# A change to a kernel

A Trainium2 kernel in raw Bass. Each change is traced through the code before it is run; then its result is given, and at the end why.

## The inputs

From the reference program:

~~~python
kernel_name = 'mk_adj_resnorm_d1_adj_256_233329'
_drawn_inputs = setup_inputs
def setup_inputs(seed: int = 0):
    np.random.seed(seed)
    _w = jnp.asarray
    def _rec_inputs():
        import jax
        import jax.numpy as jnp
        _gk = jax.random.key(seed)
        x = -0.0005207 + 1.001 * jax.random.normal(jax.random.fold_in(_gk, 1), (8, 2048, 256), jnp.float32)
        _a = jax.random.bernoulli(jax.random.fold_in(_gk, 2), 0.0078125, (8, 2048, 2048))
        _a = jnp.logical_or(_a, jnp.swapaxes(_a, -1, -2))
        _a = jnp.logical_or(_a, jnp.eye(2048, dtype=bool))
        _af = _a.astype(jnp.float32)
        _af = _af * jax.random.uniform(jax.random.fold_in(_gk, 3), (8, 2048, 2048), jnp.float32, 0.05, 1)
        adj = _af
        return x, adj
    x, adj = _rec_inputs()
    def _L0_gnn_setup():
        import math
        import jax, jax.numpy as jnp
        import numpy as np
        HIDDEN = 256
        HEADS = 8
        HEAD_DIM = HIDDEN // HEADS
        key = jax.random.key(seed)
        ks = jax.random.split(key, 8)
        b, n = (2, 4096)
        node_state = jax.random.normal(ks[0], (b, n, HIDDEN), dtype=jnp.float32)
        adjacency = jax.random.uniform(ks[1], (b, n, n), dtype=jnp.float32)
        s = 1.0 / math.sqrt(HIDDEN)
        Wq = jax.random.uniform(ks[2], (HIDDEN, HIDDEN), jnp.float32, -s, s)
        Wk = jax.random.uniform(ks[3], (HIDDEN, HIDDEN), jnp.float32, -s, s)
        Wv = jax.random.uniform(ks[4], (HIDDEN, HIDDEN), jnp.float32, -s, s)
        Wo = jax.random.uniform(ks[5], (HIDDEN, HIDDEN), jnp.float32, -s, s)
        bo = jax.random.uniform(ks[6], (HIDDEN,), jnp.float32, -s, s)
        return {'node_state': node_state, 'adjacency': adjacency, 'Wq': Wq, 'Wk': Wk, 'Wv': Wv, 'Wo': Wo, 'bo': bo}
    _L0_gnn_all = _L0_gnn_setup()
    _L0_gnn_in = {k: v for k, v in _L0_gnn_all.items() if k in ('Wq', 'Wk', 'Wv', 'Wo', 'bo', )}
    del _L0_gnn_all
    return {
        "x": x,
        "adj": adj,
        "L0_gnn_Wq": _L0_gnn_in["Wq"],
        "L0_gnn_Wk": _L0_gnn_in["Wk"],
        "L0_gnn_Wv": _L0_gnn_in["Wv"],
        "L0_gnn_Wo": _L0_gnn_in["Wo"],
        "L0_gnn_bo": _L0_gnn_in["bo"],
    }
def setup_inputs(seed=0):
    import zlib
    import numpy as np
    out = dict(_drawn_inputs(seed))
    spreads = {}
    factors = {}
    for name, (base, spread) in spreads.items():
        noise = np.random.default_rng([zlib.crc32(name.encode()), seed]).standard_normal(out[name].shape)
        drawn = base * np.exp(spread * noise) if base else spread * noise
        out[name] = jnp.asarray(drawn.astype(out[name].dtype))
    for name, factor in factors.items():
        out[name] = (out[name] * factor).astype(out[name].dtype)
    return out
~~~

## The kernel

This version passes the check below. Parts that the changes do not touch are left out, as marked.

~~~python
from contextlib import ExitStack
import concourse.bass as bass
from concourse import mybir
P = 128
F32 = mybir.dt.float32
F16 = mybir.dt.float16
ALU = mybir.AluOpType
ACT = mybir.ActivationFunctionType
AX_X = mybir.AxisListType.X
B, N, D, H = 8, 2048, 256, 8
HD = D // H
QC = 512
NC = N // QC
QT = QC // P
KT = N // P
HG = H // 4
NPASS = NC * HG
NU = NPASS * KT
DT = D // P
SCALE = float(HD) ** -0.5
ADJ_EPS = 1e-6
LN_EPS = 1e-5
X_UP, W_UP = 16.0, 64.0
DOWN = 1.0 / (X_UP * W_UP)
KROWS = 3 * HD
SROWS = KROWS + 2
RB = 4
LB = 2
NW = KT // 2
NBLK = NPASS * 2 * NW
VW = HD + 1
MAXP = QT * (N // 512)
MAX_AT = 11
PROJ_AT = 12
NORM_AT = (4, 6, 8, 12)
LEAD = 16
def block_of(i):
    j, r = divmod(i, 2 * NW)
    s, w = divmod(r, NW)
    return j, s, w
def on_vector(i, x):
    return i % 2 == 1 and x >= 2
def exp_place(i, x):
    return 6 - x if i % 2 else x + 1
# ... lines 45 to 64 left out
    more, piece = divmod((g * KT + u + 2) // 4, KT // 2)
# ... lines 66 to 68 left out
def has_max_t(j, u, last):
    return u == MAX_AT and not (last and j == NPASS - 1)
def score_items(i, order, last):
    return [] if last and i >= NBLK else [("s", i, x) for x in order]
# ... lines 73 to 80 left out
def tail_items():
    return [("proj", NC - 1, t) for t in range(QT)]
def prologue_ring_items():
    return score_items(0, (0, 1, 2, 3), False) + score_items(1, (2, 1, 0, 3), False)
RING = 3
def ring_items(items):
    return [item for item in items if item[0] not in ("max", "pvd")]
def body_items(first, last):
    return ring_items([item for i in range(NBLK) for item in block_items(i, first, last)])
def body_ring(first, last):
    start = (len(body_items(False, False)) - len(body_items(first, False))) % RING
    used = body_items(first, last)
    if last:
        used += tail_items()
    return {item: (start + n) % RING for n, item in enumerate(used)}
def prologue_ring():
    start = body_ring(True, False)[("s", LB, 0)]
    used = prologue_ring_items()
    return {item: (start + n - len(used)) % RING for n, item in enumerate(used)}
# ... lines 100 to 105 left out
def attention_layer(nc, x, adj, wq, wk, wv, wo, bo, out):
    ctx = ExitStack()
    with ctx:
        def sb(name, shape, dt):
            return ctx.enter_context(nc.sbuf_tensor(name, shape, dt))
        def sem(name):
            return ctx.enter_context(nc.semaphore(name))
        parts = nc.dram_tensor("qk_parts", [2, B * P, NC * 4 * QC], F16, kind="Internal").ap()
        HI, LO = range(2)
        v_rows = nc.dram_tensor("v_rows", [B * P, KT * D], F32, kind="Internal").ap()
        xb_rows = nc.dram_tensor("xb_rows", [B * NC * P, QT * D], F32, kind="Internal").ap()
        rscr = nc.dram_tensor("rscr", [2, 2, QC], F32, kind="Internal").ap()
# ... lines 118 to 123 left out
        adjT = sb("adjT", [P, 2, KT, QC], F32)
        adj_nat = sb("adj_nat", [P, 2, 2, QC], F32)
# ... lines 126 to 130 left out
        pw = sb("pw", [P, RB, 4, QC], F32)
# ... lines 132 to 145 left out
        flat = adjT[:, :, :, :].rearrange("p a k q -> p (a k q)")
        W = QT * D
        x_in = flat[:, 0:2 * W].rearrange("p (s t d) -> p s t d", s=2, t=QT)
        xh = flat[:, 2 * W:3 * W].bitcast(F16).rearrange("p (s k q) -> p s k q", s=2, k=DT)
        xl = flat[:, 3 * W:4 * W].bitcast(F16).rearrange("p (s k q) -> p s k q", s=2, k=DT)
        v_st = flat[:, 4 * W:6 * W].rearrange("p (s t d) -> p s t d", s=2, t=QT)
        hi_st = flat[:, 6 * W:8 * W].bitcast(F16).rearrange("p (s f q) -> p s f q", s=2, f=4)
        lo_st = flat[:, 8 * W:10 * W].bitcast(F16).rearrange("p (s f q) -> p s f q", s=2, f=4)
        w_in = flat[:, 10 * W:12 * W].rearrange("p (w o d) -> p w o d", w=4, o=DT)
        xb_st = pw[:, 0:2, :, :].rearrange("p s x q -> p (s x q)")[:, 0:2 * W].rearrange("p (s t d) -> p s t d", s=2, t=QT)
        wh, wl = (flat[:, at * W:at * W + 3 * DT * D // 2].bitcast(F16).rearrange("p (w k d) -> p w k d", w=3, k=DT)
                  for at in (12, 14))
        ps = ctx.enter_context(nc.psum_tensor("ps", [P, 8, 512], F32))
        pvd = ps[:, RING, :]
        mx_ps = ps[:, 4:8, :]
        def prologue_mx(n):
            return ps[:, 4 * (n % 2):4 * (n % 2) + 4, :]
# ... lines 163 to 165 left out
        x_ready = [sem("x_ready0"), sem("x_ready1")]
        xT_ps = sem("xT_ps"); xh_done = sem("xh_done"); xl_done = sem("xl_done")
        qk_ps = sem("qk_ps"); hi_done = sem("hi_done"); lo_done = sem("lo_done")
        v_ps = sem("v_ps"); v_done = sem("v_done")
        hi_stored = [sem("hi_stored0"), sem("hi_stored1")]
        lo_stored = [sem("lo_stored0"), sem("lo_stored1")]
        v_stored = [sem("v_stored0"), sem("v_stored1")]
# ... lines 173 to 192 left out
        xb_done = sem("xb_done"); xb_stored = [sem("xb_stored0"), sem("xb_stored1")]
# ... lines 194 to 198 left out
        NCH = B * NC
        block = ctx.enter_context(nc.Block())
        def batches(engine, body):
            with engine.Fori(0, B - 1) as b:
                body(b, False)
            body(B - 1, True)
        def attention_batches(engine, body):
            body(0, True, False)
            with engine.Fori(1, B - 1) as b:
                body(b, False, False)
            body(B - 1, False, True)
        def chunk_rows(n):
            return bass.ds(n * QC, QC)
# ... lines 212 to 221 left out
        def _(sp):
# ... lines 223 to 227 left out
            def load_x(n, s):
                sp.dma_start(x_in[:, s], x_rows[chunk_rows(n), :].rearrange("(t p) d -> p t d", p=P)
                             ).then_inc(x_ready[s], 16)
            def k_cols(part, b, rows, count, g):
                return parts[part, bass.ds(b * P + rows, count), :].rearrange("d (c f q) -> d c f q", f=4, q=QC)[:, :, 2 + g, :]
            def load_k(b, g, row):
                for h in range(4):
                    sp.dma_start(kmain[row * HD:(row + 1) * HD, g, h].rearrange("d (c q) -> d c q", q=QC),
                                 k_cols((HI, HI, LO)[row], b, h * HD, HD, g)).then_inc(k_ready[g], 16)
            def load_kn(b, g, r):
                sp.dma_start(knat[:, g, r].rearrange("d (c q) -> d c q", q=QC), k_cols((HI, LO)[r], b, 0, P, g)
                             ).then_inc(kn_ready[g], 16)
            def q_cols(part, b, k):
                at = ((k % NPASS) // HG * 4 + k % HG) * QC
                return parts[part, bass.ds(b * P + k // NPASS * P, P), at:at + QC]
            def load_q(b, k):
                for row, part in ((0, HI), (1, LO), (2, HI)):
                    sp.dma_start(qst[row * HD:(row + 1) * HD, k % 2],
                                 q_cols(part, b, k).rearrange("(h d) t -> d h t", d=HD)
                                 ).then_inc(q_ready[k % 2], 16)
            def load_qn(b, k):
                for r, part in ((0, HI), (1, LO)):
                    sp.dma_start(qnat[:, k % 2, r], q_cols(part, b, k)).then_inc(qn_ready[k % 2], 16)
            def load_v(b, g, h):
                cols = v_rows[bass.ds(b * P, P), :].rearrange("p (k d) -> p k d", d=D)[:, :, g * P + h * HD:g * P + (h + 1) * HD]
                sp.dma_start(vmain[:, g, :, h, 0:HD], cols
                             ).then_inc(v_ready[g], 16)
            def load_adj(c, piece):
                for kt in (2 * piece, 2 * piece + 1):
                    blocks = adj_rows[chunk_rows(c), kt * P:(kt + 1) * P].rearrange("(j r) (i c) -> i r j c", r=32, i=4)
                    for i in range(4):
                        sp.dma_start(adj_nat[i * 32:(i + 1) * 32, piece % 2, kt % 2].rearrange("r (j c) -> r j c", c=32),
                                     blocks[i]).then_inc(adj_in[piece % 2], 16)
            def place_maxima(b, j):
                sp.wait_ge(maxt_cp, NPASS * b + j + 1)
                for i in range(4):
                    sp.dma_start(qst[KROWS:SROWS, j % 2].rearrange("r h (t q) -> r (h t) q", t=QT)[:, :, i * 32:(i + 1) * 32],
                                 mrow[i * 32:(i + 1) * 32, :]).then_inc(mrow_in[j % 2], 16)
            def store(b, c):
                sp.wait_ge(ln_done, LEAD + NC * b + c + 1)
                sp.dma_start(out_rows[chunk_rows(NC * b + c), :].rearrange("(t p) d -> p t d", p=P), y[:, :, :]
                             ).then_inc(out_done, 16)
            load_x(0, 0)
            load_x(1, 1)
            def project_batch(b, last):
                if last:
                    for s in range(2):
                        sp.wait_ge(hi_stored[s], LEAD + 16 * NC // 2)
                        sp.wait_ge(lo_stored[s], LEAD + 16 * NC // 2)
                        sp.wait_ge(v_stored[s], LEAD + 16 * NC // 2)
                    sp.wait_ge(v_ones, 1)
                for c in range(NC):
                    n, s = b * NC + c, c % 2
                    if not (last and c >= NC - 2):
                        sp.wait_ge(xb_done, n + 1)
                        load_x(n + 2, s)
                    if last and c == 1:
                        for r in range(2):
                            load_kn(0, 0, r)
                        load_qn(0, 0)
                        load_adj(0, 0)
                    if last and c == 2:
                        load_adj(0, 1)
                        for r in range(2):
                            load_kn(0, 1, r)
                        load_qn(0, 1)
                        load_q(0, 0)
                    sp.wait_ge(lo_done, LEAD + 4 * (n + 1))
                    for which, st, stored in ((0, hi_st, hi_stored), (1, lo_st, lo_stored)):
                        sp.dma_start(parts[which, bass.ds(b * P, P), c * 4 * QC:(c + 1) * 4 * QC],
                                     st[:, s].rearrange("p f q -> p (f q)")).then_inc(stored[s], 16)
                    sp.wait_ge(v_done, LEAD + n + 1)
                    sp.dma_start(v_rows[bass.ds(b * P, P), c * QT * D:(c + 1) * QT * D],
                                 v_st[:, s].rearrange("p t d -> p (t d)")
                                 ).then_inc(v_stored[s], 16)
                    sp.wait_ge(xb_done, n + 1)
                    sp.dma_start(xb_rows[bass.ds(n * P, P), :], xb_st[:, s].rearrange("p t d -> p (t d)")
                                 ).then_inc(xb_stored[s], 16)
            batches(sp, project_batch)
            for row in range(3):
                load_k(0, 0, row)
            for s in range(2):
                sp.wait_ge(hi_stored[s], LEAD + 16 * B * NC // 2)
                sp.wait_ge(lo_stored[s], LEAD + 16 * B * NC // 2)
                sp.wait_ge(v_stored[s], LEAD + 16 * B * NC // 2)
                sp.wait_ge(xb_stored[s], LEAD + 16 * B * NC // 2)
            for piece in range(2, KT // 2 + 2):
                sp.wait_ge(adjt_cp, 2 * piece - 2)
                load_adj(piece // (KT // 2), piece % (KT // 2))
                if piece < 6:
                    load_v(0, 0, piece - 2)
            place_maxima(0, 0)
            def raw_out(b, j, s):
                c, g = divmod(j, HG)
                sp.wait_ge(evac, LEAD + 2 * (NPASS * b + j) + s + 1)
                sp.wait_ge(y_done, LEAD + QT * (NC * b + c - 1))
                for h in range(2):
                    sp.dma_start(rin[h * 64:(h + 1) * 64, s], pvd_s[h * 64 + HD:h * 64 + VW, s]
                                 ).then_inc(raw_in[s], 16)
                for h in range(2):
                    row = (2 * s + h) * HD
                    sp.dma_start(attnT[row:row + HD, c % 2, g], pvd_s[h * 64:h * 64 + HD, s]
                                 ).then_inc(raw_in[s], 16)
            def rcp_out(b, j, s):
                J = NPASS * b + j
# ... lines 333 to 402 left out
        def _(pe):
# ... lines 404 to 407 left out
            for w in range(4):
                for k in range(DT):
                    for o in range(DT):
                        mm = nc.tensor.transpose(ps[:, w, k * D + o * P:k * D + (o + 1) * P],
                                                 w_in[:, w, o, k * P:(k + 1) * P], ident[:, :])
                mm.then_inc(wT_ps, 1)
            pe.wait_ge(wh_done, 4)
            pe.wait_ge(wl_done, 3)
            def transpose_x(n, s, loads):
                pe.wait_ge(x_ready[s], 16 * loads)
                for k in range(DT):
                    for t in range(QT):
                        mm = nc.tensor.transpose(ps[:, k, t * P:(t + 1) * P],
                                                 x_in[:, s, t, k * P:(k + 1) * P], ident[:, :])
                    mm.then_inc(xT_ps, 1)
            def product(out, left, right):
                pairs = ((0, 0), (0, 1), (1, 0))
                for i, (l, r) in enumerate(pairs):
                    for k in range(DT):
                        mm = nc.tensor.matmul(out, left[l][k], right[r][k], start=(i == 0 and k == 0),
                                              stop=(i == len(pairs) - 1 and k == DT - 1))
                return mm
            def project_batch(b, last):
                for c in range(NC):
                    n, s = b * NC + c, c % 2
                    x_parts = [[part[:, s, k, :] for k in range(DT)] for part in (xh, xl)]
                    pe.wait_ge(xl_done, DT * (n + 1))
                    for f in range(4):
                        pe.wait_ge(lo_done, LEAD + 4 * n - 3 + f)
                        w_parts = [[part[:, f // 2, k, (f % 2) * P:(f % 2 + 1) * P] for k in range(DT)]
                                   for part in (wh, wl)]
                        product(ps[:, 2 + f, :], w_parts, x_parts).then_inc(qk_ps, 1)
                    if not (last and c == NC - 1):
                        transpose_x(n + 1, (c + 1) % 2, b * (NC // 2) + (c + 1) // 2 + 1)
                    pe.wait_ge(v_done, LEAD + n)
                    w_parts = [[part[:, 2, k, :] for k in range(DT)] for part in (wh, wl)]
                    for t in range(QT):
                        tile = [[x[:, t * P:(t + 1) * P] for x in part] for part in x_parts]
                        mm = product(ps[:, 6 + t // 2, (t % 2) * D:(t % 2 + 1) * D], tile, w_parts)
                    mm.then_inc(v_ps, 1)
            transpose_x(0, 0, 1)
            batches(pe, project_batch)
            pe.wait_ge(xl_done, DT * B * NC)
            pe.wait_ge(lo_done, LEAD + 4 * B * NC)
            pe.wait_ge(v_done, LEAD + B * NC)
            pe.wait_ge(k_ones, 1)
            def max_group(b, k, p, banks):
                J, g = NPASS * b + k, k % HG
                t, kc = divmod(p, N // 512)
                if p == 0:
                    pe.wait_ge(qn_ready[k % 2], 32 * (NPASS // 2 * b + k // 2 + 1))
                    if k % NPASS < HG:
                        pe.wait_ge(kn_ready[g], 32 * (b + 1 + k // NPASS))
                pairs = ((0, 0), (0, 1), (1, 0))
                for i, (l, r) in enumerate(pairs):
                    for h in range(4):
                        rows = slice(h * HD, (h + 1) * HD)
                        mm = nc.tensor.matmul(banks[:, h, :], qnat[rows, k % 2, l, t * P:(t + 1) * P],
                                              knat[rows, g, r, kc * 512:(kc + 1) * 512],
                                              start=(i == 0), stop=(i == len(pairs) - 1))
                mm.then_inc(max_mm, 1)
            def score(b, i, x, bank):
                j, s, w = block_of(i)
                g, kt, h = j % HG, 2 * w + x // 2, 2 * s + x % 2
                if s == 0 and w == 0 and x == 0:
                    pe.wait_ge(mrow_in[j % 2], 64 * (NPASS // 2 * b + j // 2 + 1))
                    pe.wait_ge(q_ready[j % 2], 48 * (NPASS // 2 * b + j // 2 + 1))
                    if j % NPASS < HG:
                        pe.wait_ge(k_ready[g], 192 * (b + 1 + j // NPASS))
                for half in range(2):
                    keys = slice(kt * P + half * 64, kt * P + half * 64 + 64)
                    mm = nc.tensor.matmul(bank[half * 64:half * 64 + 64, :], kmain[:, g, h, keys],
                                          qst[:, j % 2, h, :], start=True, stop=True)
                mm.then_inc(st_a if on_vector(i, x) else st_b, 1)
            def ring_item(item, bank, b):
                kind, k = item[0], item[1]
                if kind == "s":
                    score(b, k, item[2], bank)
                else:
                    t = item[2]
                    if t == 0:
                        pe.wait_ge(attn_done, LEAD + HG * (NC * b + k + 1))
                    for g in range(HG):
                        mm = nc.tensor.matmul(bank[:, 0:D], attnT[:, k % 2, g, t * P:(t + 1) * P], woT[:, g, :],
                                              start=(g == 0), stop=(g == HG - 1))
                    mm.then_inc(proj_mm, 1)
            def ring_run(item, held, banks, b):
                bank = banks[item]
                if bank in held:
                    s, value = consumed(held[bank], b)
                    pe.wait_ge(s, value)
                ring_item(item, ps[:, bank, :], b)
                held[bank] = item
            units = [(0, p) for p in range(MAXP)] + [(1, p) for p in range(2 * NW - MAX_AT)]
            for n, (k, p) in enumerate(units):
                if n >= 2:
                    pe.wait_ge(max_red, n - 1)
                max_group(0, k, p, prologue_mx(n))
            pe.wait_ge(max_red, len(units))
# ... lines 507 to 543 left out
        def _(act):
# ... lines 545 to 550 left out
            def x_high(n, s):
                for k in range(DT):
                    act.wait_ge(xT_ps, DT * n + k + 1)
                    if k == 0:
                        act.wait_ge(v_ps, LEAD + n - 1)
                    nc.scalar.activation(xh[:, s, k, :], ps[:, k, :], ACT.Copy, scale=X_UP).then_inc(xh_done, 1)
            def project_batch(b, last):
                for c in range(NC):
                    n, s = b * NC + c, c % 2
                    act.wait_ge(hi_stored[s], LEAD + 16 * (b * (NC // 2) + c // 2))
                    for f in range(4):
                        act.wait_ge(qk_ps, 4 * n + f + 1)
                        nc.scalar.activation(hi_st[:, s, f, :], ps[:, 2 + f, :], ACT.Copy, scale=DOWN
                                             ).then_inc(hi_done, 1)
                    if not (last and c == NC - 1):
                        x_high(n + 1, (c + 1) % 2)
            x_high(0, 0)
            batches(act, project_batch)
            act.wait_ge(v_ps, LEAD + B * NC)
            for s in range(2):
                act.wait_ge(hi_stored[s], LEAD + 16 * B * NC // 2)
                act.wait_ge(lo_stored[s], LEAD + 16 * B * NC // 2)
                act.wait_ge(v_stored[s], LEAD + 16 * B * NC // 2)
                act.wait_ge(xb_stored[s], LEAD + 16 * B * NC // 2)
            def add_eps(b, cc, piece):
                act.wait_ge(adj_in[piece % 2], 128 * ((NC * b + cc) * (KT // 4) + piece // 2 + 1))
                part = adj_nat[:, piece % 2].rearrange("p k q -> p (k q)")
                nc.scalar.activation(part, part, ACT.Copy, bias=ADJ_EPS).then_inc(eps_done, 1)
            def split_maxima(b, k):
                J = NPASS * b + k
                act.wait_ge(m_ready, J + 1)
                if not isinstance(b, int) or b > 0 or k > 0:
                    act.wait_ge(maxt_cp, J)
                nc.scalar.activation(mparts[:, 0, :], m16[:, :, 0], ACT.Copy, scale=-1.0).then_inc(mhi, 1)
                act.wait_ge(mhi, J + 1)
                nc.scalar.activation(m16[:, :, 1], mparts[:, 0, :], ACT.Copy).then_inc(mhi_back, 1)
            def exponent(item, bank, b):
                i, x = item[1], item[2]
                half = NBLK // 2 * b + i // 2
                if on_vector(i, x):
                    act.wait_ge(st_a, 2 * half + x - 1)
                    nc.scalar.activation(bank, bank, ACT.Exp, scale=SCALE).then_inc(exp_a, 1)
                else:
                    if x == i % 2:
                        act.wait_ge(pv_done, NBLK * b + i + 1)
                    act.wait_ge(st_b, 6 * half + exp_place(i, x))
                    nc.scalar.activation(pw[:, i % RB, x, :], bank, ACT.Exp, scale=SCALE).then_inc(exp_b, 1)
            def normalize(b, c, t):
                if t == 0:
                    act.wait_ge(nmean_done, LEAD + NC * b + c + 1)
                norm = nc.scalar.activation(y[:, t, :], y[:, t, :], ACT.Identity,
                                            scale=rstd[:, t:t + 1], bias=nmean[:, t:t + 1])
                if t == QT - 1:
                    norm.then_inc(ln_done, 1)
            for piece in range(KT // 2 + 1):
                add_eps(0, piece // (KT // 2), piece % (KT // 2))
            split_maxima(0, 0)
# ... lines 608 to 610 left out
            def attend_batch(b, first, last):
                banks = body_ring(first, last)
                for i in range(NBLK):
                    j, s, w = block_of(i)
                    c, g, u = j // HG, j % HG, NW * s + w
                    if has_max_t(j, u, last):
                        split_maxima(b, j + 1)
                    for item in block_items(i, first, last):
                        if item[0] == "s":
                            exponent(item, ps[:, banks[item], :], b)
                    piece = adj_eps(j, u, last)
                    if piece:
                        add_eps(b, *piece)
                    if g == 1 and u in NORM_AT and not (first and c == 0):
                        normalize(b, c - 1, NORM_AT.index(u))
                if last:
                    for t in range(QT):
                        normalize(b, NC - 1, t)
            attention_batches(act, attend_batch)
        @block.vector
        def _(dve):
# ... lines 632 to 638 left out
            def x_low(n, s):
                dve.wait_ge(v_ps, LEAD + n - 1)
                for k in range(DT):
                    dve.wait_ge(xh_done, DT * n + k + 1)
                    nc.vector.scalar_tensor_tensor(xl[:, s, k, :], ps[:, k, :], X_UP, xh[:, s, k, :],
                                                   ALU.mult, ALU.subtract).then_inc(xl_done, 1)
            def project_batch(b, last):
                for c in range(NC):
                    n, s = b * NC + c, c % 2
                    stored = b * (NC // 2) + c // 2
                    dve.wait_ge(lo_stored[s], LEAD + 16 * stored)
                    for f in range(4):
                        dve.wait_ge(hi_done, 4 * n + f + 1)
                        nc.vector.scalar_tensor_tensor(lo_st[:, s, f, :], ps[:, 2 + f, :], DOWN, hi_st[:, s, f, :],
                                                       ALU.mult, ALU.subtract).then_inc(lo_done, 1)
                    if not (last and c == NC - 1):
                        x_low(n + 1, (c + 1) % 2)
                    dve.wait_ge(v_stored[s], LEAD + 16 * stored)
                    dve.wait_ge(v_ps, LEAD + n + 1)
                    nc.vector.tensor_scalar(v_st[:, s].rearrange("p t d -> p (t d)"),
                                            ps[:, 6:8, :].rearrange("p a q -> p (a q)"), DOWN, None, ALU.mult
                                            ).then_inc(v_done, 1)
            x_low(0, 0)
            batches(dve, project_batch)
            def weights_a(b, i, x, bank):
                j, s, w = block_of(i)
                c, g = divmod(j, HG)
                if g == 0 and s == 0:
                    dve.wait_ge(adjt_cp, (NC * b + c) * KT + 2 * w + 2)
                dve.wait_ge(pv_done, NBLK * b + i + 1)
                dve.wait_ge(exp_a, NBLK * b + i + x - 2)
                nc.vector.tensor_tensor(pw[:, i % RB, x, :], bank, adjT[:, c % 2, 2 * w + 1, :], ALU.mult
                                        ).then_inc(mul_a, 1)
            def turn_adj(b, cc, kt):
                dve.wait_ge(eps_done, (NC * b + cc) * (KT // 2) + kt // 2 + 1)
                if kt == 0 and cc > 0:
                    dve.wait_ge(mul_a, LEAD + NBLK * b + 2 * HG * NW * (cc - 1))
                    dve.wait_ge(mul_b, LEAD + NBLK * b + 2 * HG * NW * (cc - 1))
                nc.vector.transpose(adjT[:, cc % 2, kt, :], adj_nat[:, kt // 2 % 2, kt % 2, :]).then_inc(adjt_cp, 1)
            def max_out(b, k, p, banks):
                J = NPASS * b + k
                t, kc = divmod(p, N // 512)
                dve.wait_ge(max_mm, J * MAXP + p + 1)
                nc.vector.tensor_reduce(mpart[:, k % 2, :, t, kc], banks, AX_X, ALU.max).then_inc(max_red, 1)
                if p == MAXP - 1:
                    dve.wait_ge(max_red, (J + 1) * MAXP)
                    nc.vector.tensor_reduce(m16[:, :, 0], mpart[:, k % 2].rearrange("p h t k -> p (h t) k"),
                                            AX_X, ALU.max).then_inc(m_ready, 1)
            def turn_maxima(b, k):
                J = NPASS * b + k
                dve.wait_ge(mhi_back, J + 1)
                with nc.allow_low_precision(reason="the low half of a value, from two addends"):
                    nc.vector.tensor_reduce(mparts[:, 1, :], m16[:, :, :], AX_X, ALU.add, negate=True).then_inc(mlo, 1)
                dve.wait_ge(mlo, J + 1)
                if not isinstance(b, int) or b > 0 or k > 0:
                    dve.wait_ge(mrow_in[(k - 1) % 2], 64 * (NPASS // 2 * b + (k - 1) // 2 + 1))
                nc.vector.transpose(mrow[:, :], mparts[:, :, :].rearrange("p r n -> p (r n)")).then_inc(maxt_cp, 1)
# ... lines 696 to 699 left out
            def reciprocal_out(b, j, s):
                J = NPASS * b + j
# ... lines 702 to 705 left out
            def ring_out(item, bank, b):
                kind, k = item[0], item[1]
                J = NPASS * b + k
                C = NC * b + k
                if kind == "proj":
# ... lines 711 to 713 left out
                    dve.wait_ge(proj_mm, QT * C + t + 1)
                    nc.vector.tensor_tensor(y[:, t, :], bank[:, 0:D], y[:, t, :], ALU.add).then_inc(y_done, 1)
                    dve.wait_ge(y_done, LEAD + QT * C + t + 1)
                    nc.vector.bn_stats(stats[:, t, :], y[:, t, :]).then_inc(st_done, 1)
            def aggregate(b, c, t):
                nc.vector.bn_aggr(mv[:, t, :], stats[:, t, :]).then_inc(var_done, 1)
            units = [(0, p) for p in range(MAXP)] + [(1, p) for p in range(2 * NW - MAX_AT)]
            for n, (k, p) in enumerate(units):
                max_out(0, k, p, prologue_mx(n))
                if n < KT:
                    turn_adj(0, 0, n)
            turn_maxima(0, 0)
# ... lines 726 to 769 left out
        def _(pool):
# ... lines 771 to 816 left out
            def norm_scalars(b, c):
                C = NC * b + c
# ... lines 819 to 830 left out
            def attend_batch(b, first, last):
                for i in range(NBLK):
                    j, s, w = block_of(i)
                    c, g, u = j // HG, j % HG, NW * s + w
                    if not (last and i + LB >= NBLK):
                        weights_b(b, i + LB)
                    if u == 7 and not (first and j == 0):
                        attn_scale(*((b, j - 1) if j else (b - 1, NPASS - 1)))
                    if g == 1 and u == 1 and not (first and c == 0):
                        norm_scalars(b, c - 1)
                if last:
                    attn_scale(b, NPASS - 1)
                    norm_scalars(b, NC - 1)
            attention_batches(pool, attend_batch)
_INS = ["x", "adj", "L0_gnn_Wq", "L0_gnn_Wk", "L0_gnn_Wv", "L0_gnn_Wo", "L0_gnn_bo"]
def kernel(**inputs):
# ... lines 847 to 852 left out
    for name in _INS:
        a = _np.ascontiguousarray(inputs[name])
        arrays[f"in_{name}"] = a
        args.append(nc.dram_tensor(f"in_{name}", a.shape, _mybir.dt.from_np(a.dtype), kind="ExternalInput").ap())
    out = nc.dram_tensor("out", (B, N, D), F32, kind="ExternalOutput")
# ... lines 858 to 861 left out
~~~

## The check

Each version is built for the chip and then run in the instruction-level simulator with its race detector on. The run must end, and the outputs must be finite and agree with the reference within bounds. A version can fail by a data race, a semaphore race, a deadlock, NaN or inf, wrong values, a read of memory that it has not written, or a refusal by the build. The simulator fills memory that was never written with NaN and refuses most reads of bytes that still belong to an earlier tile. The race detector takes semaphore waits and drains, with what follows from them, as order. Queue order serves between TensorE's matmuls and transposes, except in the row-tile case below; on another engine it does not order a compute instruction's write after an earlier compute instruction's read, whatever the distance. It also counts as data races, when nothing orders them, two engines on one PSUM bank and 32-partition quadrant, reads included; two matmuls from different row tiles of one tiling mode into one bank and quadrant; and two Pool instructions in which different Q7 cores both read or both write the same 16 partitions, the cores being counted from each operand's start partition. A wait on an engine's compute instruction covers its earlier compute instructions. Most reads of SBUF or PSUM bytes last written under another tensor's name are refused, padding included.

## Change 1, to the kernel above

~~~diff
--- before.py
+++ after.py
@@ -34,6 +34,12 @@
 PROJ_AT = 12
 NORM_AT = (4, 6, 8, 12)
 LEAD = 16
+NCH = B * NC
+PIECES = KT // 2
+EPS_CH = 1
+TURN_CH = 2
+KN_CH = 6
+MAX_CH = PIECES + TURN_CH
 def block_of(i):
     j, r = divmod(i, 2 * NW)
     s, w = divmod(r, NW)
@@ -66,6 +72,13 @@
     if last and c + 1 + more >= NC:
         return None
     return c + 1 + more, piece
+def early_unit(n):
+    m = n - MAX_CH
+    if not 0 <= m < MAXP + 2 * NW - MAX_AT:
+        return None
+    return divmod(m, MAXP)
+SPLIT_CH = MAX_CH + MAXP
+PLACE_CH = SPLIT_CH + 2
 def has_max_t(j, u, last):
     return u == MAX_AT and not (last and j == NPASS - 1)
 def score_items(i, order, last):
@@ -143,23 +156,22 @@
         mv = sb("mv", [P, QT, 2], F32)
         rstd = sb("rstd", [P, QT], F32)
         nmean = sb("nmean", [P, QT], F32)
-        flat = adjT[:, :, :, :].rearrange("p a k q -> p (a k q)")
         W = QT * D
+        flat = adjT[:, 1].rearrange("p k q -> p (k q)")
         x_in = flat[:, 0:2 * W].rearrange("p (s t d) -> p s t d", s=2, t=QT)
         xh = flat[:, 2 * W:3 * W].bitcast(F16).rearrange("p (s k q) -> p s k q", s=2, k=DT)
         xl = flat[:, 3 * W:4 * W].bitcast(F16).rearrange("p (s k q) -> p s k q", s=2, k=DT)
-        v_st = flat[:, 4 * W:6 * W].rearrange("p (s t d) -> p s t d", s=2, t=QT)
-        hi_st = flat[:, 6 * W:8 * W].bitcast(F16).rearrange("p (s f q) -> p s f q", s=2, f=4)
-        lo_st = flat[:, 8 * W:10 * W].bitcast(F16).rearrange("p (s f q) -> p s f q", s=2, f=4)
-        w_in = flat[:, 10 * W:12 * W].rearrange("p (w o d) -> p w o d", w=4, o=DT)
-        xb_st = pw[:, 0:2, :, :].rearrange("p s x q -> p (s x q)")[:, 0:2 * W].rearrange("p (s t d) -> p s t d", s=2, t=QT)
-        wh, wl = (flat[:, at * W:at * W + 3 * DT * D // 2].bitcast(F16).rearrange("p (w k d) -> p w k d", w=3, k=DT)
-                  for at in (12, 14))
+        hi_st = flat[:, 4 * W:6 * W].bitcast(F16).rearrange("p (s f q) -> p s f q", s=2, f=4)
+        lo_st = flat[:, 6 * W:8 * W].bitcast(F16).rearrange("p (s f q) -> p s f q", s=2, f=4)
+        flat_pw = pw[:, :, :, :].rearrange("p r x q -> p (r x q)")
+        wh, wl = (flat_pw[:, at * W:at * W + 3 * DT * D // 2].bitcast(F16).rearrange("p (w k d) -> p w k d", w=3, k=DT)
+                  for at in (0, 2))
+        w_in = flat_pw[:, 4 * W:6 * W].rearrange("p (w o d) -> p w o d", w=4, o=DT)
+        v_st = flat_pw[:, 4 * W:6 * W].rearrange("p (s t d) -> p s t d", s=2, t=QT)
+        xb_st = flat_pw[:, 6 * W:8 * W].rearrange("p (s t d) -> p s t d", s=2, t=QT)
         ps = ctx.enter_context(nc.psum_tensor("ps", [P, 8, 512], F32))
         pvd = ps[:, RING, :]
         mx_ps = ps[:, 4:8, :]
-        def prologue_mx(n):
-            return ps[:, 4 * (n % 2):4 * (n % 2) + 4, :]
         w_ready = sem("w_ready"); bo_ready = sem("bo_ready")
         const_ready = sem("const_ready"); ident_zero = sem("ident_zero"); k_ones = sem("k_ones")
         wT_ps = sem("wT_ps"); wh_done = sem("wh_done"); wl_done = sem("wl_done")
@@ -196,12 +208,14 @@
         x_rows = x.rearrange("b n d -> (b n) d")
         adj_rows = adj.rearrange("b q k -> (b q) k")
         out_rows = out.rearrange("b n d -> (b n) d")
-        NCH = B * NC
         block = ctx.enter_context(nc.Block())
         def batches(engine, body):
             with engine.Fori(0, B - 1) as b:
                 body(b, False)
             body(B - 1, True)
+        def chunks(body):
+            for n in range(NCH):
+                body(n)
         def attention_batches(engine, body):
             body(0, True, False)
             with engine.Fori(1, B - 1) as b:
@@ -269,54 +283,55 @@
                              ).then_inc(out_done, 16)
             load_x(0, 0)
             load_x(1, 1)
-            def project_batch(b, last):
-                if last:
+            def early_loads(n):
+                if n in (EPS_CH, EPS_CH + 1):
+                    load_adj(0, n - EPS_CH)
+                elif EPS_CH + 2 <= n < EPS_CH + PIECES + 2:
+                    piece = n - EPS_CH
+                    sp.wait_ge(adjt_cp, 2 * piece - 2)
+                    load_adj(piece // PIECES, piece % PIECES)
+                if n == KN_CH:
                     for s in range(2):
                         sp.wait_ge(hi_stored[s], LEAD + 16 * NC // 2)
                         sp.wait_ge(lo_stored[s], LEAD + 16 * NC // 2)
                         sp.wait_ge(v_stored[s], LEAD + 16 * NC // 2)
                     sp.wait_ge(v_ones, 1)
-                for c in range(NC):
-                    n, s = b * NC + c, c % 2
-                    if not (last and c >= NC - 2):
-                        sp.wait_ge(xb_done, n + 1)
-                        load_x(n + 2, s)
-                    if last and c == 1:
-                        for r in range(2):
-                            load_kn(0, 0, r)
-                        load_qn(0, 0)
-                        load_adj(0, 0)
-                    if last and c == 2:
-                        load_adj(0, 1)
-                        for r in range(2):
-                            load_kn(0, 1, r)
-                        load_qn(0, 1)
-                        load_q(0, 0)
-                    sp.wait_ge(lo_done, LEAD + 4 * (n + 1))
-                    for which, st, stored in ((0, hi_st, hi_stored), (1, lo_st, lo_stored)):
-                        sp.dma_start(parts[which, bass.ds(b * P, P), c * 4 * QC:(c + 1) * 4 * QC],
-                                     st[:, s].rearrange("p f q -> p (f q)")).then_inc(stored[s], 16)
-                    sp.wait_ge(v_done, LEAD + n + 1)
-                    sp.dma_start(v_rows[bass.ds(b * P, P), c * QT * D:(c + 1) * QT * D],
-                                 v_st[:, s].rearrange("p t d -> p (t d)")
-                                 ).then_inc(v_stored[s], 16)
+                if n in (KN_CH, KN_CH + 4):
+                    for r in range(2):
+                        load_kn(0, (n - KN_CH) // 4, r)
+                    load_qn(0, (n - KN_CH) // 4)
+                if n == KN_CH + 6:
+                    load_q(0, 0)
+                if KN_CH + 7 <= n < KN_CH + 10:
+                    load_k(0, 0, n - KN_CH - 7)
+                if KN_CH + 10 <= n < KN_CH + 14:
+                    load_v(0, 0, n - KN_CH - 10)
+                if n == PLACE_CH:
+                    place_maxima(0, 0)
+            def project_chunk(n):
+                b, c = divmod(n, NC)
+                s = c % 2
+                if n < NCH - 2:
                     sp.wait_ge(xb_done, n + 1)
-                    sp.dma_start(xb_rows[bass.ds(n * P, P), :], xb_st[:, s].rearrange("p t d -> p (t d)")
-                                 ).then_inc(xb_stored[s], 16)
-            batches(sp, project_batch)
-            for row in range(3):
-                load_k(0, 0, row)
+                    load_x(n + 2, s)
+                early_loads(n)
+                sp.wait_ge(lo_done, LEAD + 4 * (n + 1))
+                for which, st, stored in ((0, hi_st, hi_stored), (1, lo_st, lo_stored)):
+                    sp.dma_start(parts[which, bass.ds(b * P, P), c * 4 * QC:(c + 1) * 4 * QC],
+                                 st[:, s].rearrange("p f q -> p (f q)")).then_inc(stored[s], 16)
+                sp.wait_ge(v_done, LEAD + n + 1)
+                sp.dma_start(v_rows[bass.ds(b * P, P), c * QT * D:(c + 1) * QT * D],
+                             v_st[:, s].rearrange("p t d -> p (t d)")
+                             ).then_inc(v_stored[s], 16)
+                sp.wait_ge(xb_done, n + 1)
+                sp.dma_start(xb_rows[bass.ds(n * P, P), :], xb_st[:, s].rearrange("p t d -> p (t d)")
+                             ).then_inc(xb_stored[s], 16)
+            chunks(project_chunk)
             for s in range(2):
-                sp.wait_ge(hi_stored[s], LEAD + 16 * B * NC // 2)
-                sp.wait_ge(lo_stored[s], LEAD + 16 * B * NC // 2)
-                sp.wait_ge(v_stored[s], LEAD + 16 * B * NC // 2)
-                sp.wait_ge(xb_stored[s], LEAD + 16 * B * NC // 2)
-            for piece in range(2, KT // 2 + 2):
-                sp.wait_ge(adjt_cp, 2 * piece - 2)
-                load_adj(piece // (KT // 2), piece % (KT // 2))
-                if piece < 6:
-                    load_v(0, 0, piece - 2)
-            place_maxima(0, 0)
+                sp.wait_ge(hi_stored[s], LEAD + 16 * NCH // 2)
+                sp.wait_ge(lo_stored[s], LEAD + 16 * NCH // 2)
+                sp.wait_ge(v_stored[s], LEAD + 16 * NCH // 2)
+                sp.wait_ge(xb_stored[s], LEAD + 16 * NCH // 2)
             def raw_out(b, j, s):
                 c, g = divmod(j, HG)
                 sp.wait_ge(evac, LEAD + 2 * (NPASS * b + j) + s + 1)
@@ -413,9 +428,12 @@
                 mm.then_inc(wT_ps, 1)
             pe.wait_ge(wh_done, 4)
             pe.wait_ge(wl_done, 3)
-            def transpose_x(n, s, loads):
-                pe.wait_ge(x_ready[s], 16 * loads)
+            def transpose_x(n):
+                s = n % 2
+                pe.wait_ge(x_ready[s], 16 * (n // 2 + 1))
                 for k in range(DT):
+                    if n:
+                        pe.wait_ge(lo_done, LEAD + 4 * n - 3 + k)
                     for t in range(QT):
                         mm = nc.tensor.transpose(ps[:, k, t * P:(t + 1) * P],
                                                  x_in[:, s, t, k * P:(k + 1) * P], ident[:, :])
@@ -427,30 +445,6 @@
                         mm = nc.tensor.matmul(out, left[l][k], right[r][k], start=(i == 0 and k == 0),
                                               stop=(i == len(pairs) - 1 and k == DT - 1))
                 return mm
-            def project_batch(b, last):
-                for c in range(NC):
-                    n, s = b * NC + c, c % 2
-                    x_parts = [[part[:, s, k, :] for k in range(DT)] for part in (xh, xl)]
-                    pe.wait_ge(xl_done, DT * (n + 1))
-                    for f in range(4):
-                        pe.wait_ge(lo_done, LEAD + 4 * n - 3 + f)
-                        w_parts = [[part[:, f // 2, k, (f % 2) * P:(f % 2 + 1) * P] for k in range(DT)]
-                                   for part in (wh, wl)]
-                        product(ps[:, 2 + f, :], w_parts, x_parts).then_inc(qk_ps, 1)
-                    if not (last and c == NC - 1):
-                        transpose_x(n + 1, (c + 1) % 2, b * (NC // 2) + (c + 1) // 2 + 1)
-                    pe.wait_ge(v_done, LEAD + n)
-                    w_parts = [[part[:, 2, k, :] for k in range(DT)] for part in (wh, wl)]
-                    for t in range(QT):
-                        tile = [[x[:, t * P:(t + 1) * P] for x in part] for part in x_parts]
-                        mm = product(ps[:, 6 + t // 2, (t % 2) * D:(t % 2 + 1) * D], tile, w_parts)
-                    mm.then_inc(v_ps, 1)
-            transpose_x(0, 0, 1)
-            batches(pe, project_batch)
-            pe.wait_ge(xl_done, DT * B * NC)
-            pe.wait_ge(lo_done, LEAD + 4 * B * NC)
-            pe.wait_ge(v_done, LEAD + B * NC)
-            pe.wait_ge(k_ones, 1)
             def max_group(b, k, p, banks):
                 J, g = NPASS * b + k, k % HG
                 t, kc = divmod(p, N // 512)
@@ -466,6 +460,34 @@
                                               knat[rows, g, r, kc * 512:(kc + 1) * 512],
                                               start=(i == 0), stop=(i == len(pairs) - 1))
                 mm.then_inc(max_mm, 1)
+            def project_chunk(n):
+                s = n % 2
+                x_parts = [[part[:, s, k, :] for k in range(DT)] for part in (xh, xl)]
+                pe.wait_ge(xl_done, DT * (n + 1))
+                for f in range(4):
+                    if f == 2:
+                        pe.wait_ge(v_done, LEAD + n)
+                    w_parts = [[part[:, f // 2, k, (f % 2) * P:(f % 2 + 1) * P] for k in range(DT)]
+                               for part in (wh, wl)]
+                    product(ps[:, f, :], w_parts, x_parts).then_inc(qk_ps, 1)
+                if n < NCH - 1:
+                    transpose_x(n + 1)
+                unit = early_unit(n)
+                if unit:
+                    pe.wait_ge(max_red, n - MAX_CH)
+                    max_group(0, *unit, mx_ps)
+                w_parts = [[part[:, 2, k, :] for k in range(DT)] for part in (wh, wl)]
+                for t in range(QT):
+                    if t % 2 == 0:
+                        pe.wait_ge(lo_done, LEAD + 4 * n + 3 + t // 2)
+                    tile = [[x[:, t * P:(t + 1) * P] for x in part] for part in x_parts]
+                    mm = product(ps[:, 2 + t // 2, (t % 2) * D:(t % 2 + 1) * D], tile, w_parts)
+                mm.then_inc(v_ps, 1)
+            transpose_x(0)
+            chunks(project_chunk)
+            pe.wait_ge(lo_done, LEAD + 4 * NCH)
+            pe.wait_ge(v_done, LEAD + NCH)
+            pe.wait_ge(k_ones, 1)
             def score(b, i, x, bank):
                 j, s, w = block_of(i)
                 g, kt, h = j % HG, 2 * w + x // 2, 2 * s + x % 2
@@ -498,12 +520,6 @@
                     pe.wait_ge(s, value)
                 ring_item(item, ps[:, bank, :], b)
                 held[bank] = item
-            units = [(0, p) for p in range(MAXP)] + [(1, p) for p in range(2 * NW - MAX_AT)]
-            for n, (k, p) in enumerate(units):
-                if n >= 2:
-                    pe.wait_ge(max_red, n - 1)
-                max_group(0, k, p, prologue_mx(n))
-            pe.wait_ge(max_red, len(units))
             held = {}
             for item in prologue_ring_items():
                 ring_run(item, held, prologue_ring(), 0)
@@ -554,24 +570,6 @@
                     if k == 0:
                         act.wait_ge(v_ps, LEAD + n - 1)
                     nc.scalar.activation(xh[:, s, k, :], ps[:, k, :], ACT.Copy, scale=X_UP).then_inc(xh_done, 1)
-            def project_batch(b, last):
-                for c in range(NC):
-                    n, s = b * NC + c, c % 2
-                    act.wait_ge(hi_stored[s], LEAD + 16 * (b * (NC // 2) + c // 2))
-                    for f in range(4):
-                        act.wait_ge(qk_ps, 4 * n + f + 1)
-                        nc.scalar.activation(hi_st[:, s, f, :], ps[:, 2 + f, :], ACT.Copy, scale=DOWN
-                                             ).then_inc(hi_done, 1)
-                    if not (last and c == NC - 1):
-                        x_high(n + 1, (c + 1) % 2)
-            x_high(0, 0)
-            batches(act, project_batch)
-            act.wait_ge(v_ps, LEAD + B * NC)
-            for s in range(2):
-                act.wait_ge(hi_stored[s], LEAD + 16 * B * NC // 2)
-                act.wait_ge(lo_stored[s], LEAD + 16 * B * NC // 2)
-                act.wait_ge(v_stored[s], LEAD + 16 * B * NC // 2)
-                act.wait_ge(xb_stored[s], LEAD + 16 * B * NC // 2)
             def add_eps(b, cc, piece):
                 act.wait_ge(adj_in[piece % 2], 128 * ((NC * b + cc) * (KT // 4) + piece // 2 + 1))
                 part = adj_nat[:, piece % 2].rearrange("p k q -> p (k q)")
@@ -602,12 +600,28 @@
                                             scale=rstd[:, t:t + 1], bias=nmean[:, t:t + 1])
                 if t == QT - 1:
                     norm.then_inc(ln_done, 1)
-            for piece in range(KT // 2 + 1):
-                add_eps(0, piece // (KT // 2), piece % (KT // 2))
-            split_maxima(0, 0)
+            def project_chunk(n):
+                s = n % 2
+                act.wait_ge(hi_stored[s], LEAD + 16 * (n // 2))
+                for f in range(4):
+                    act.wait_ge(qk_ps, 4 * n + f + 1)
+                    nc.scalar.activation(hi_st[:, s, f, :], ps[:, f, :], ACT.Copy, scale=DOWN).then_inc(hi_done, 1)
+                if n < NCH - 1:
+                    x_high(n + 1, (n + 1) % 2)
+                if EPS_CH <= n <= EPS_CH + PIECES:
+                    piece = n - EPS_CH
+                    add_eps(0, piece // PIECES, piece % PIECES)
+                if n == SPLIT_CH:
+                    split_maxima(0, 0)
+            x_high(0, 0)
+            chunks(project_chunk)
+            act.wait_ge(v_ps, LEAD + NCH)
             for item in prologue_ring_items():
                 if item[0] == "s":
                     exponent(item, ps[:, prologue_ring()[item], :], 0)
+            for s in range(2):
+                act.wait_ge(v_stored[s], LEAD + 16 * NCH // 2)
+                act.wait_ge(xb_stored[s], LEAD + 16 * NCH // 2)
             def attend_batch(b, first, last):
                 banks = body_ring(first, last)
                 for i in range(NBLK):
@@ -642,24 +656,6 @@
                     dve.wait_ge(xh_done, DT * n + k + 1)
                     nc.vector.scalar_tensor_tensor(xl[:, s, k, :], ps[:, k, :], X_UP, xh[:, s, k, :],
                                                    ALU.mult, ALU.subtract).then_inc(xl_done, 1)
-            def project_batch(b, last):
-                for c in range(NC):
-                    n, s = b * NC + c, c % 2
-                    stored = b * (NC // 2) + c // 2
-                    dve.wait_ge(lo_stored[s], LEAD + 16 * stored)
-                    for f in range(4):
-                        dve.wait_ge(hi_done, 4 * n + f + 1)
-                        nc.vector.scalar_tensor_tensor(lo_st[:, s, f, :], ps[:, 2 + f, :], DOWN, hi_st[:, s, f, :],
-                                                       ALU.mult, ALU.subtract).then_inc(lo_done, 1)
-                    if not (last and c == NC - 1):
-                        x_low(n + 1, (c + 1) % 2)
-                    dve.wait_ge(v_stored[s], LEAD + 16 * stored)
-                    dve.wait_ge(v_ps, LEAD + n + 1)
-                    nc.vector.tensor_scalar(v_st[:, s].rearrange("p t d -> p (t d)"),
-                                            ps[:, 6:8, :].rearrange("p a q -> p (a q)"), DOWN, None, ALU.mult
-                                            ).then_inc(v_done, 1)
-            x_low(0, 0)
-            batches(dve, project_batch)
             def weights_a(b, i, x, bank):
                 j, s, w = block_of(i)
                 c, g = divmod(j, HG)
@@ -674,6 +670,10 @@
                 if kt == 0 and cc > 0:
                     dve.wait_ge(mul_a, LEAD + NBLK * b + 2 * HG * NW * (cc - 1))
                     dve.wait_ge(mul_b, LEAD + NBLK * b + 2 * HG * NW * (cc - 1))
+                if isinstance(b, int) and b == 0 and cc == 1 and kt == KT // 2:
+                    for s in range(2):
+                        dve.wait_ge(hi_stored[s], LEAD + 16 * NCH // 2)
+                        dve.wait_ge(lo_stored[s], LEAD + 16 * NCH // 2)
                 nc.vector.transpose(adjT[:, cc % 2, kt, :], adj_nat[:, kt // 2 % 2, kt % 2, :]).then_inc(adjt_cp, 1)
             def max_out(b, k, p, banks):
                 J = NPASS * b + k
@@ -717,12 +717,32 @@
                     nc.vector.bn_stats(stats[:, t, :], y[:, t, :]).then_inc(st_done, 1)
             def aggregate(b, c, t):
                 nc.vector.bn_aggr(mv[:, t, :], stats[:, t, :]).then_inc(var_done, 1)
-            units = [(0, p) for p in range(MAXP)] + [(1, p) for p in range(2 * NW - MAX_AT)]
-            for n, (k, p) in enumerate(units):
-                max_out(0, k, p, prologue_mx(n))
-                if n < KT:
-                    turn_adj(0, 0, n)
-            turn_maxima(0, 0)
+            def project_chunk(n):
+                s = n % 2
+                dve.wait_ge(lo_stored[s], LEAD + 16 * (n // 2))
+                for f in range(4):
+                    dve.wait_ge(hi_done, 4 * n + f + 1)
+                    nc.vector.scalar_tensor_tensor(lo_st[:, s, f, :], ps[:, f, :], DOWN, hi_st[:, s, f, :],
+                                                   ALU.mult, ALU.subtract).then_inc(lo_done, 1)
+                if n < NCH - 1:
+                    x_low(n + 1, (n + 1) % 2)
+                dve.wait_ge(v_stored[s], LEAD + 16 * (n // 2))
+                dve.wait_ge(v_ps, LEAD + n + 1)
+                nc.vector.tensor_scalar(v_st[:, s].rearrange("p t d -> p (t d)"),
+                                        ps[:, 2:4, :].rearrange("p a q -> p (a q)"), DOWN, None, ALU.mult
+                                        ).then_inc(v_done, 1)
+                if TURN_CH <= n < TURN_CH + PIECES:
+                    for kt in (2 * (n - TURN_CH), 2 * (n - TURN_CH) + 1):
+                        turn_adj(0, 0, kt)
+                unit = early_unit(n)
+                if unit:
+                    max_out(0, *unit, mx_ps)
+                if n == SPLIT_CH + 1:
+                    turn_maxima(0, 0)
+            x_low(0, 0)
+            chunks(project_chunk)
+            dve.wait_ge(xb_done, NCH)
+            dve.wait_ge(v_ps, LEAD + NCH)
             for item in prologue_ring_items():
                 if on_vector(item[1], item[2]):
                     weights_a(0, item[1], item[2], ps[:, prologue_ring()[item], :])
~~~

### Trace

1. Hunks in order.
 - Constants: NCH=32, PIECES=8, EPS_CH=1, TURN_CH=2, KN_CH=6, MAX_CH=10. `early_unit`, SPLIT_CH=26, PLACE_CH=28.
 - Staging: `x_in, xh, xl, hi_st, lo_st` in `adjT[:, 1]`; `wh, wl, w_in, v_st, xb_st` in `pw`. `prologue_mx` is gone.
 - SP: the chunk loop is unrolled, with `early_loads` for adj_nat, knat, qnat, qst, kmain, vmain and the maxima.
 - PE: q/k products in banks 0-3, v in banks 2-3, maxima in banks 4-7. The old prologue units and their last wait go.
 - ACT: eps and split inside the chunks; hi/lo stored waits removed; v/xb stored waits moved after the prologue exponents.
 - DVE: turns, max_out and turn_maxima inside the chunks; a new wait in `turn_adj`; final waits on `xb_done` and `v_ps`.

2. Layout. W=1024 floats. `adjT[:, 1]` is 16*512=8192=8W: x_in 0-2W, xh 2-3W, xl 3-4W, hi_st 4-6W, lo_st 6-8W. All fit exactly. `pw` is 4*4*512=8W. wh takes 768 floats from 0 and wl 768 from 2W. w_in and v_st share 4-6W, and xb_st is 6-8W. Ring slot i%4 covers 2W, so slot 0 meets wh, slot 1 wl, slot 2 v_st and slot 3 xb_st. No size grows. The views stay under the tensors adjT and pw, and each is written before it is read as before.

3. Does v_st overwrite w_in too early? DVE writes v_st first in chunk 0 after `dve.wait_ge(v_ps, LEAD + n + 1)`. PE increments that after its weight transposes, and a wait on an engine's compute instruction covers its earlier compute instructions. The printed readers of w_in are those transposes.

4. PSUM banks 0 and 1. Chunk n: `pe.wait_ge(xl_done, DT * (n + 1))` means DVE has read both x transposes, each after xh_done, so ACT has too. Products f=0,1 may overwrite them. `transpose_x(n+1)` waits `LEAD + 4*(n+1) - 3 + k` = LEAD+4n+1+k, the lo read of f=k. At n=0 this is LEAD+1, LEAD+2; at n=30, LEAD+121, LEAD+122. That read follows hi_done f=k, so both readers are finished.

5. Banks 2 and 3. f=2 waits `v_done, LEAD + n`, so v of chunk n-1 is out. The v product for t=0 waits LEAD+4n+3 (f=2 read), and t=2 waits LEAD+4n+4 (f=3 read). DVE reads banks 2:4 after v_ps. At n=0 the weight transposes sat in banks 0-3, and wh_done and wl_done are waited for first.

6. Is there a cycle? PE chunk n's v needs lo f=3, which needs qk_ps f=3, issued earlier. DVE runs `x_low(n+1)` before waiting on v_ps n+1; that needs x_high(n+1), which needs transpose_x(n+1), issued by PE before v. x_low's own wait is `LEAD + (n+1) - 1`=LEAD+n, v of chunk n-1. x(n+1) was loaded at SP chunk n-1. No ring closes.

7. Staging reuse. xh[s] for n+1 was read by v of n-1, and x_high waits v_ps LEAD+n. hi_st waits hi_stored LEAD+16*(n//2), chunk n-2's store; n=2 gives LEAD+16. SP issues that store after lo_done, covering DVE's read of hi_st. lo_st and v_st have equal waits.

8. Adjacency pieces. SP loads piece 0 at n=1, piece 1 at n=2, then piece n-1 for n=3..10 behind adjt_cp 2*piece-2. n=3: piece 2 waits 2, and DVE turns kt 0,1 at the end of chunk 2. n=9: piece 8 is (1,0), waits 14, met at DVE chunk 8. n=10: piece 9 waits 16, met at chunk 9. ACT adds eps to piece n-1 for n=1..9, nine pieces as before. DVE chunk 9 turns piece 7, needing eps_done 8 from ACT chunk 8. Does SP blocking at n=9 starve DVE chunk 8? That chunk needs x 9 (loaded at SP 7) and stores of chunk 6, both issued. The turns write `adjT[:, 0]`, free of staging now. adj_in gains 128 per piece, and the next load of that slot follows turn, eps and wait, so increments do not mix.

9. Early reads of DRAM at n=6. Waits are hi/lo/v_stored LEAD+32, two chunks per slot of batch 0, while chunk 4's store may be in flight. Could its partial increments stand in for chunk 2's? The Trainium skill's DMA page warns about exactly that for DMAs sharing a semaphore. Here ACT waits hi_stored LEAD+32 before writing chunk 4, and DVE waits on lo_stored and v_stored likewise before lo_done and v_done, so SP issues chunk 4's stores only once 32 has fully arrived. Later stores go to rows of other batches. K loads at n=13..15, v at 16..19, q at 12: the old counts, 192, 4 DMAs and 48.

10. `v_ones` is now waited for at n=6 rather than n=28. Pool's printed lines do not show where it rises; it was already required before SP loaded the last x chunks, so it came before Pool's last chunks. That it comes before Pool's chunk loop is not shown.

11. Maxima. early_unit gives n=10..25 → (0,0..15) and n=26..30 → (1,0..4), 21 units. PE waits max_red n-10: 0 at 10, 20 at 30, exactly the units before. max_out waits J*16+p+1, 1 at n=10 and 21 at n=30. qn/kn for k=0 load at n=6, for k=1 at n=10, before n=26. A (0, 0) tuple is non-empty, so `if unit` holds. Each row tile h writes its own bank 4+h. The removed `max_red, len(units)` wait: PE's closing v_done LEAD+32 comes from DVE chunk 31, after max_out of chunk 30, so it covers 21.

12. m_ready rises at DVE 25; ACT splits at 26; DVE turns maxima at 27 on mhi_back 1; SP places at 28 on maxt_cp 1. DVE 27 needs x 28, loaded at SP 26. No block on SP 28. mparts, m16 and mrow have no earlier user.

13. Prologue exponents write slots 0 and 1 over wh and wl. `act.wait_ge(v_ps, LEAD + NCH)` covers every PE read, and PE had waited wl_done for DVE's read of wh. DVE's weights_a for block 1 follows its own v_ps wait and exp_a. Slots 2 and 3: ACT waits v_stored and xb_stored LEAD+256 before block 2. DVE's block 3 multiply waits for its exp_a, so it is behind that. weights_b and its waits are left out; Pool is unaltered.

14. Turning adjT slot 1. kt 0-7 cover x_in, xh, xl. The `mul_a` wait for cc=1 is only LEAD; what orders this? `dve.wait_ge(v_ps, LEAD + NCH)` covers PE and, through xl_done 64, DVE's own reads of xh. `xb_done, NCH` covers Pool's reads of x_in. kt 8-15 cover hi_st and lo_st; at kt==8 with b=0, cc=1 DVE waits both stores to LEAD+16*16, their totals, which also imply lo_done. adj_turn's order is left out, but kt counts up in the printed counts.

15. Other removed waits: ACT's hi/lo stored waits guarded adjT staging, which ACT does not write. SP still waits for all stores before attention. New operands keep their engine, dtype and partition start.

16. Weighing. Every count agreed and no cycle or open overlap was found. The riskiest new access is the turn of adjT[:, 1] over x_in, xh, hi_st and lo_st, closed by the waits on `xb_done`, `v_ps` and the kt == KT // 2 stores. What is left is in unseen Pool lines. The forecast is a pass.

Verdict before the run: it passes the check (chance of passing: 82 in 100).

### Result

The version passed the check. It also gave the right result on a Trainium2 chip.

## Why change 1 passed

A near version failed with a data race:

~~~text
RaceCondition: Single-core race (core 0)
WRITE(adj_nat) without proper synchronization with prior op WRITE(adj_nat) that updates adj_in1 to 528, but this WRITE only waited on adj_in1 >= 512. Both are SDMA packets (numbered per (queue, engine) ring, over the whole run, in the order their producers registered them): prior is packets on HWDGE queue of SP (qSPDynamicHW) engines 0,1,2,3,4,5,6,7,8,9,10,11,12,13,14,15 (#134 on engine 0); current is packets on HWDGE queue of SP (qSPDynamicHW) engines 0,1,2,3,4,5,6,7,8,9,10,11,12,13,14,15 (#151 on engine 0): same ring (engine 0), but no packet from #134 up to (not including) #151 carries DMB  [cut]
[cut]
~~~

From that version to this one:

~~~diff
--- before.py
+++ after.py
@@ -307,8 +307,4 @@
                 if KN_CH + 10 <= n < KN_CH + 14:
                     load_v(0, 0, n - KN_CH - 10)
-                if n == EPS_CH + PIECES + 2:
-                    piece = PIECES + 1
-                    sp.wait_ge(adjt_cp, 2 * piece - 2)
-                    load_adj(1, 1)
                 if n == PLACE_CH:
                     place_maxima(0, 0)
~~~

The easiest place to break was the reuse of `adj_nat`'s two slots by SP's early loads. Each `load_adj` issues 8 DMAs, adding 128 to `adj_in[piece % 2]`. The branch `elif EPS_CH + 2 <= n < EPS_CH + PIECES + 2:` runs for n=3..10 and issues pieces 2..9 once each, behind `sp.wait_ge(adjt_cp, 2 * piece - 2)`. For piece 9 that is 16: DVE has turned piece 7, which followed ACT's `add_eps` on `adj_in1` >= 512. Slot 1 is then full-counted and free.

The near version had one more block, `if n == EPS_CH + PIECES + 2:`, at n=11, issuing `load_adj(1, 1)`, which is piece 9 again, behind the same `adjt_cp` 16. That wait was already met and says nothing of the first copy. The message fits: the prior write takes `adj_in1` to 528 = 512 + 16, the first increment of piece 9, and the second write had waited only for 512.

The deciding rule is from the message, and the DMA page agrees: a DMA's write is not ordered after an earlier DMA's write by sharing a queue or engine; a wait on the first one's full semaphore count orders it. The version here has no second issue; its chunk loop loads piece 9 once. A run of the near version on the chip is not run.

The trace in hindsight. The forecast was right. Step 8 decided it: it walked pieces 0 to 9 once each, gave every reload its `adjt_cp` wait and checked pieces 2, 8 and 9 (2, 14 and 16), so no piece is issued twice; the near version had the same waits but issued piece 9 again. Step 15 is false in "adjT staging, which ACT does not write": `hi_st` and `xh` lie in `adjT[:, 1]` and ACT writes both; the true fact is that the printed ACT lines after the chunk loop write no part of adjT. Step 10 (when Pool raises `v_ones`), step 13 (`weights_b`) and step 14 (`adj_turn`) rested partly on left-out lines; the pass settles these for the simulator, and the chip run gave the right result.

To carry over. When prologue loads are moved into a software-pipelined loop, list which piece each trip issues and check that every load into a reused slot comes behind a wait that cannot be met before the slot's latest load and its readers are done; a second load behind an already met wait is not ordered after the first load's write, even on the same DMA queue.
